# A change to a kernel

A Trainium2 kernel in Tile. Each change is traced through the code before it is run; then its result is given, and at the end why.

## The inputs

From the reference program:

~~~python
kernel_name = 'mk_seq_postln_d1_jaxref_r4_3487b8'
~~~

The reference program's inputs, by name, type and shape:

~~~text
L0_attn_x: float32 [8, 512, 256]
L0_attn_c_attn_w: float32 [768, 256]
L0_attn_c_attn_b: float32 [768]
L0_attn_q2l_w: float32 [32, 16]
L0_attn_q2l_b: float32 [32]
L0_attn_kv2l_w: float32 [32, 16]
L0_attn_kv2l_b: float32 [32]
L0_attn_l2o_w: float32 [16, 32]
L0_attn_l2o_b: float32 [16]
L0_attn_wqk_w: float32 [32, 32]
L0_attn_wqk_b: float32 [32]
L0_attn_cproj_w: float32 [256, 256]
L0_attn_cproj_b: float32 [256]
L0_ffn_norm_g: float32 [256]
L0_ffn_norm_b: float32 [256]
L0_ffn_slot_g: float32 [256]
L0_ffn_slot_b: float32 [256]
L0_ffn_scale: float32 [1]
L0_ffn_slot_embeds: float32 [16, 64, 256]
L0_ffn_Wg: float32 [16, 256, 512]
L0_ffn_bg: float32 [16, 512]
L0_ffn_Wu: float32 [16, 256, 512]
L0_ffn_bu: float32 [16, 512]
L0_ffn_Wd: float32 [16, 512, 256]
L0_ffn_bd: float32 [16, 256]
~~~

## The kernel

This version passes the check below. Parts that the changes do not touch are left out, as marked.

~~~python
import math
from contextlib import ExitStack
import numpy as np
import concourse.bass as bass
import concourse.tile as tile
from concourse import mybir
from concourse.masks import make_identity
from concourse._compat import with_exitstack
F32 = mybir.dt.float32
F32R = mybir.dt.float32r
BF16 = mybir.dt.bfloat16
FP16 = mybir.dt.float16
AF = mybir.ActivationFunctionType
ALU = mybir.AluOpType
AX = mybir.AxisListType
PSUM = bass.MemoryType.PSUM
DRAM = bass.MemoryType.DRAM
P = 128
T = 512
C = 256
H = 16
HD = 16
L = 32
E = 16
S = 64
F = 512
NS = E * S
NB = T // P
EPS = 1e-5
SCALE = L ** -0.5
# ... lines 31 to 59 stand in the diff
@with_exitstack
def tile_block(ctx: ExitStack, tc: tile.TileContext, a, out):
    nc = tc.nc
    x_in = a["x"]
    B = x_in.shape[0]
# ... lines 65 to 71 stand in the diff
    def ps(shape, name, tag="m"):
        return pp.tile(shape, F32, tag=tag, name=name)
    def big(shape, name, dt=F32):
        return mp.tile(shape, dt, "c16", name)
    def split(hi, lo, src, lo_eng=None):
        nc.scalar.copy(hi, src)
        (lo_eng or nc.vector).tensor_tensor(lo, src, hi.bitcast(F32), ALU.subtract)
    def mm3(o, a_hl, b_hl, first, last):
        (ah, al), (bh, bl) = a_hl, b_hl
        nc.tensor.matmul(o, ah, bh, start=first, stop=False)
        nc.tensor.matmul(o, ah, bl, start=False, stop=False)
        nc.tensor.matmul(o, al, bh, start=False, stop=last)
    def layernorm_stats(src, n):
        mv = cp.tile([P, NB, 2], F32, "lnmv")
        for i in range(n):
            st = cp.tile([P, 6], F32, "lnst")
            nc.vector.bn_stats(st, src[:, i, :])
            nc.vector.bn_aggr(mv[:, i, :], st)
        rs = cp.tile([P, NB], F32, "lnrs")
        nc.gpsimd.tensor_scalar(rs[:, :n], mv[:, :n, 1], EPS, None, ALU.add)
        nc.gpsimd.tensor_tensor(rs[:, :n], rs[:, :n], neghalf[:, :n], ALU.pow)
        return mv, rs
    def normalise(dst, src, n, mv, rs):
        for i in range(n):
            nc.vector.tensor_scalar(
                dst[:, i, :], src[:, i, :], mv[:, i, 0:1], rs[:, i : i + 1], ALU.subtract, ALU.mult
            )
    def turned(src, hl, cc, tag="m"):
        pt = ps([P, T], "turn", tag)
        for n in range(NB):
# ... lines 102 to 108 stand in the diff
        nc.sync.dma_start(xt, x_in[b].rearrange("(n p) c -> p n c", p=P))
        seq.setdefault(b, {})["xt"] = xt
    load(0)
    ident = cp.tile([P, P], F32, "ident")
    make_identity(nc, ident)
    neghalf = cp.tile([P, 8], F32, "neghalf")
    nc.gpsimd.memset(neghalf, -0.5)
    tmp = big([P, 4224], "setup")
    used = [0]
    def part(t, off, shape):
        v = t[: shape[0], off : off + math.prod(shape[1:])]
        names = "abcd"[: len(shape) - 1]
        if len(names) > 1:
            sizes = {k: n for k, n in zip(names[1:], shape[2:])}
            v = v.rearrange(f"p ({' '.join(names)}) -> p {' '.join(names)}", **sizes)
        return v
# ... lines 125 to 139 left out
    bm64 = small(a["bm64"], [P, 4], nc.scalar)
    wqk = small(a["wqk_w"], [L, L], nc.scalar)
    Jm = small(a["j"], [P, P], nc.scalar)
    cb = take([P, 6])
    nc.sync.dma_start(cb, a["c_attn_b"].rearrange("(n p) -> p n", p=P), allow_slow_non_contiguous=True)
    l2o = small(a["l2o_w"], [HD, L], nc.sync)
    kvb = small(col("kv2l_b"), [L, 1], nc.sync)
# ... lines 147 to 169 stand in the diff
    qb_c = cp.tile([P, 4], F32, "qb_c")
    kb_c = cp.tile([P, 4], F32, "kb_c")
    wqkb_c = cp.tile([P, 1], F32, "wqkb_c")
    g_b = cp.tile([P, C], F32, "g_b")
    b_b = cp.tile([P, C], F32, "b_b")
    bg_c = cp.tile([P, E * 4], F32, "bg_c")
    bu_c = cp.tile([P, E * 4], F32, "bu_c")
    identb = cp.tile([P, P], BF16, "identb")
    maskb = cp.tile([P, P], BF16, "maskb")
    def repeated(src, k, outer, n, inner=1):
# ... lines 180 to 183 left out
        pt = ps([P, n], "prod")
        nc.tensor.matmul(pt, lhsT, rhs, start=True, stop=True)
# ... lines 186 to 208 left out
    for dst, BD, base in ((wk, BDk, 2), (wq, BDq, 0)):
        for cc in range(2):
# ... lines 211 to 226 left out
    pt = ps([P, 8], "bias")
# ... lines 228 to 238 left out
    pt = ps([P, L], "prod")
# ... lines 240 to 242 left out
    M1 = take([P, P])
    nc.vector.tensor_tensor(
        M1.rearrange("p (h l) -> p h l", h=4),
        wr.unsqueeze(1).to_broadcast([P, 4, L]),
        bm64.unsqueeze(2).to_broadcast([P, 4, L]),
        ALU.mult,
    )
    pt = ps([P, P + 1], "m2p")
    nc.tensor.matmul(pt[:, :P], Jm, M1, start=True, stop=True)
    we = take([L, 4, 2, 16])
    nc.vector.tensor_copy(we, halves(i32).unsqueeze(1).to_broadcast([L, 4, 2, 16]))
# ... lines 254 to 260 stand in the diff
    l2oT = take([L, HD])
    nc.vector.tensor_copy(l2oT, pt)
    g_rep = product(kv_t, l2oT, HD)
    BDg = take([P, P])
    nc.vector.tensor_tensor(
        BDg.rearrange("p (h n) -> p h n", n=HD),
        g_rep.unsqueeze(1).to_broadcast([P, 8, HD]),
        bm16.unsqueeze(2).to_broadcast([P, 8, HD]),
        ALU.mult,
    )
    for cc in range(2):
        pt = ps([P, C], "wvp", "s2")
        for hf in range(2):
            nc.tensor.matmul(
# ... lines 275 to 284 stand in the diff
        out=maskb, in_=maskb, pattern=[[-1, P]], compare_op=ALU.is_ge, fill=NEG, base=0, channel_multiplier=1
    )
    def output_weights():
        l2oT8 = repeated(l2oT, L, 8, HD)
        i16 = repeated(ident[:HD, :HD], HD, 8, HD)
        pt = ps([P, 2], "cvp")
        for hf in range(2):
# ... lines 292 to 297 left out
        woT = mp.tile([P, 2, C], F32, "c2", "woT")
        for cc in range(2):
            pt = ps([P, C], "cpp")
            for n in range(2):
                nc.tensor.transpose(pt[:, n * P : (n + 1) * P], cproj[:, n, cc * P : (cc + 1) * P], ident)
            nc.vector.tensor_copy(woT[:, cc, :], pt)
            split(wo[0][:, cc, :], wo[1][:, cc, :], woT[:, cc, :])
        pt = ps([P, C], "bop")
        for cc in range(2):
            nc.tensor.matmul(
                pt, cv[:, cc : cc + 1].to_broadcast([P, P]), woT[:, cc, :], start=(cc == 0), stop=(cc == 1)
# ... lines 309 to 337 stand in the diff
                blk = slice(n * P, (n + 1) * P)
                for cc in range(2):
                    mm3(pt[:, i, :], [t[:, cc, blk] for t in xT], [t[:, cc, :] for t in wv], cc == 0, cc == 1)
            ns = slice(n2 * 2, n2 * 2 + 2)
            v1, v2, v3 = (V[:, b % 2, ns, :, i * HD : (i + 1) * HD] for i in range(3))
            pt = pt.rearrange("p n (h d) -> p n h d", d=HD)
# ... lines 344 to 411 stand in the diff
            nc.tensor.matmul(pr, M2, st["s"], start=True, stop=False)
            nc.tensor.matmul(pr, M1, st["c"], start=False, stop=True)
            nc.scalar.activation(o[:, 0, :], pr, AF.Identity, bias=wqkb_c)
# ... lines 415 to 438 stand in the diff
                nc.tensor.matmul(
                    pt[:, i, :], Q3[0:96, h0 + i, qb * P : (qb + 1) * P], K3[0:96, h0 + i, :n], start=True, stop=False
                )
# ... lines 442 to 465 stand in the diff
    outs = {}
    def pass2(g, h):
        st = {}
        def block(k):
            Q3, K3 = stack(g)
            if k == 0:
                st["pr"] = mp.tile([P, 1280], F32, "c5", "pr")
            pr = st["pr"]
# ... lines 474 to 499 stand in the diff
            eng.tensor_tensor(pt[:, 1, :], pr, pt[:, 0, :], ALU.subtract)
            probs[g, h] = (pt[:, 0, :], pt[:, 1, :])
        yield lambda: block(0)
# ... lines 503 to 576 stand in the diff
                for cc in range(2):
                    mm3(pt[:, i, :], [t[:, cc, blk] for t in yT], [t[:, cc, :] for t in wo], cc == 0, cc == 1)
            nc.vector.tensor_tensor(xb[:, n2 * 2 : n2 * 2 + 2, :], pt, xb[:, n2 * 2 : n2 * 2 + 2, :], ALU.add)
# ... lines 580 to 595 stand in the diff
            nc.sync.dma_start(v["g"], a["slot_g"].partition_broadcast(P))
            nc.sync.dma_start(v["b"], a["slot_b"].partition_broadcast(P))
            nc.sync.dma_start(v["s"], a["scale"].partition_broadcast(P))
            nc.sync.dma_start(g_b, a["norm_g"].partition_broadcast(P))
            nc.sync.dma_start(b_b, a["norm_b"].partition_broadcast(P))
            for dst, name in ((bg_c, "bg"), (bu_c, "bu")):
                t = mp.tile([E * 4, P], F32, "c2", "bs")
                nc.sync.dma_start(t, a[name].rearrange("e (n f) -> (e n) f", f=P))
                pt = ps([P, E * 4], name + "_p")
                nc.tensor.transpose(pt, t, ident[: E * 4, : E * 4])
                nc.vector.tensor_copy(dst, pt)
        yield first
        def pair(k):
            sr = mp.tile([P, 2, C], F32, "c2", "sr")
            rows = a["slot_embeds"].rearrange("e s d -> (e s) d").rearrange("(n p) d -> p n d", p=P)
            nc.sync.dma_start(sr, rows[:, 2 * k : 2 * k + 2, :])
            mv, rs = layernorm_stats(sr, 2)
            normalise(sr, sr, 2, mv, rs)
# ... lines 614 to 785 stand in the diff
    def hidden(e, d, s, f):
        pts = []
        for w, tag in ((d[0], "s1"), (d[1], "s2")):
            pt = ps([P, NT], "gup", tag)
            for cc in range(2):
                mm3(pt, [t[:, cc, f * P : (f + 1) * P] for t in w], [t[:, cc, :] for t in s], cc == 0, cc == 1)
            pts.append(pt)
        g = mp.tile([P, NT], F32, "c2", "g")
# ... lines 794 to 796 left out
        h = mp.tile([P, 2, NT], F32R, "c5", "h")
        split(h[:, 0, :], h[:, 1, :], g)
        return h
    def result(e, d, bd, h, tb):
# ... lines 801 to 803 left out
        pt = ps([P, C], "eop", ("m", "m", "qk", "pv")[tb])
# ... lines 805 to 808 left out
                [t[:, f, :] for t in d[2]],
                f == 0,
                f == 3,
            )
        o = (e % 2) * S
        for i in range(2):
            nc.vector.tensor_tensor(
# ... lines 816 to 823 stand in the diff
        if e + 1 < E:
# ... lines 825 to 849 stand in the diff
    for k in range(AHEAD):
        weights_for(k)
    for k in range(NB * B):
        b, n = divmod(k, NB)
        if k + AHEAD < NB * B:
            weights_for(k + AHEAD)
        if n == 1 and b + 1 < B:
            rows[b + 1] = rows_of(b + 1)
        es, x1 = ecs.pop(k)
# ... lines 859 to 865 stand in the diff
        x1 = x1.unsqueeze(1)
        mv, rs = layernorm_stats(x1, 1)
        normalise(x1, x1, 1, mv, rs)
        nc.sync.dma_start(out[b].rearrange("(n p) c -> p n c", p=P)[:, n, :], x1[:, 0, :])
_ATTN = ["x", "c_attn_w", "c_attn_b", "q2l_w", "q2l_b", "kv2l_w", "kv2l_b", "l2o_w", "l2o_b", "wqk_w", "wqk_b",
         "cproj_w", "cproj_b"]
_FFN = ["norm_g", "norm_b", "slot_g", "slot_b", "scale", "slot_embeds", "Wg", "bg", "Wu", "bu", "Wd", "bd"]
def _shape_constants():
    inv = np.float32(1.0) / np.power(np.float32(10000.0), np.arange(0, L, 2, dtype=np.float32) / np.float32(L))
    fr = np.outer(np.arange(T, dtype=np.float32), inv.astype(np.float32)).astype(np.float32)
    cos = np.tile(np.cos(fr).T, (8, 1)).astype(np.float32)
    sin = np.tile(np.sin(fr).T, (8, 1)).astype(np.float32)
# ... lines 878 to 885 left out
def kernel(**inputs):
# ... lines 887 to 890 left out
    src = {n: inputs[f"L0_attn_{n}"] for n in _ATTN}
# ... lines 892 to 902 left out
~~~

## The check

Each version is built for the chip and then run in the instruction-level simulator with its race detector on. The run must end, and the outputs must be finite and agree with the reference within bounds. A version can fail by a data race, a semaphore race, a deadlock, NaN or inf, wrong values, a read of memory that it has not written, or a refusal by the build. The simulator fills memory that was never written with NaN and refuses most reads of bytes that still belong to an earlier tile. Tile gives a tile its slot at its first write; tiles of one tag take their slots in the order in which the code first writes them, while other ready work may be reordered; a deadlock over slots is found when the kernel is built.

## Change 1, to the kernel above

~~~diff
--- before.py
+++ after.py
@@ -31,29 +31,29 @@
 NEG = -1.0e30
 OFF = (0, 512, 1024, 896)
 VW = 3 * HD + 1
-VF = HD + 1
 SHIFT = 12 * math.log(2.0) / SCALE
-WEIGHTS = ("p", "p", "p", "f")
-LAG = 2
-SLOTS = {"c16": 7, "c5": 6, "c4": 10, "c2": 7}
+WEIGHTS = ("p", "p")
+COMB = "pv"
+SLOTS = {"c16": 5, "c5": 6, "c4": 15, "c2": 14}
 BANKS = {"m": 2, "qk": 1, "s1": 2, "s2": 2, "pv": 1}
+AT = {
+    "load": (-6.0, -5.9), "prologue": (-4.2, -2.6), "project_k": (-2.4, -1.6), "project_q": (-1.6, -1.0),
+    "stack": (-0.9, -0.8), "pass1": (0.1, 1.0), "pass2": (1.35, 2.35), "pv": (2.25, 3.25), "epilogue": (10.4, 11.6),
+    "prepare": (12.0, 12.8), "route": (13.0, 20.6),
+}
 class Bufs:
     def __init__(self, pool, **bufs):
         self.pool, self.bufs = pool, bufs
     def tile(self, shape, dt=F32, tag=None, name=None):
         return self.pool.tile(shape, dt, tag=tag, name=name or tag, bufs=self.bufs.get(tag, 1))
 def merge(streams):
-    live = []
-    for span, steps in streams:
+    order = []
+    for i, ((start, end), steps) in enumerate(streams):
         steps = list(steps)
-        if steps:
-            live.append([span[0], (span[1] - span[0]) / len(steps), steps])
-    while live:
-        s = min(live, key=lambda v: v[0])
-        s[2].pop(0)()
-        s[0] += s[1]
-        if not s[2]:
-            live.remove(s)
+        for k, step in enumerate(steps):
+            order.append((start + (end - start) * k / len(steps), i, k, step))
+    for _, _, _, step in sorted(order, key=lambda v: v[:3]):
+        step()
 def chain(*gens):
     for g in gens:
         yield from g
@@ -65,7 +65,7 @@
     def pool(name, space=None, **bufs):
         kw = {} if space is None else {"space": space}
         return Bufs(ctx.enter_context(tc.tile_pool(name=name, bufs=1, **kw)), **bufs)
-    dp = pool("dp", DRAM, q_d=3, k_d=2)
+    dp = pool("dp", DRAM, q_d=4, k_d=3)
     pp = pool("pp", PSUM, **BANKS)
     cp = pool("cp", nm=2, nr=2, mx=2, rz=2, ys=1, lnmv=3, lnst=3, lnrs=3, nms=2, sums=2, rz1=3, mn=2)
     mp = pool("mp", **SLOTS)
@@ -102,7 +102,10 @@
             nc.tensor.transpose(pt[:, n * P : (n + 1) * P], src[:, n, cc * P : (cc + 1) * P], ident)
         split(hl[0][:, cc, :], hl[1][:, cc, :], pt)
     x1_d = [dp.tile([P, NB, C], F32, f"x1_{b}") for b in range(B)]
-    ec_d = [dp.tile([NB, P, 8, P], F32, f"ec_{b}") for b in range(B)]
+    lg_d = [dp.tile([P, NB, 8, P], F32, f"lg_{b}") for b in range(B)]
+    mx_d = [dp.tile([NB, P], F32, f"mx_{b}") for b in range(B)]
+    sl_d = [dp.tile([P, 4, 2, B, S], F32, f"sl_{q}") for q in range(4)]
+    se_d = dp.tile([8, P, 2, 2, P], F32, "se_d")
     seq = {}
     def load(b):
         xt = mp.tile([P, NB, C], F32, "c4", "xt")
@@ -147,23 +150,23 @@
     q2b = small(col("q2l_b"), [L, 1], nc.sync)
     wqb = small(col("wqk_b"), [L, 1], nc.sync)
     l2ob = small(col("l2o_b"), [HD, 1], nc.sync)
-    misc = big([P, 3584], "misc", F32R)
+    misc = big([P, 2560], "misc", F32R)
     def keep(src, off):
         dst = part(misc, off, list(src.shape)).bitcast(F32)
         nc.sync.dma_start(dst, src)
         return dst
-    tabs = []
-    for name in ("cos", "sin"):
-        t = mp.tile([P, T], F32, "c2", name)
-        nc.sync.dma_start(t, a[name])
-        tabs.append(t)
-    cosT, sinT = (keep(t, 2048 + i * T) for i, t in enumerate(tabs))
+    tables = big([P, 1024 + NB * H * VW], "tables")
+    cosT, sinT = (part(tables, i * T, [P, T]) for i in range(2))
+    V = part(tables, 1024, [P, NB * H * VW]).bitcast(BF16)
+    V = V.rearrange("p (b n h w) -> p b n h w", b=2, n=NB, h=H)
+    for i, name in enumerate(("cos", "sin")):
+        nc.sync.dma_start((cosT, sinT)[i], a[name])
     cproj = mp.tile([P, 2, C], F32, "c2", "cproj")
     nc.sync.dma_start(cproj, a["cproj_w"].rearrange("(n p) c -> p n c", p=P))
     cpb = small(a["cproj_b"].partition_broadcast(P), [P, C], nc.sync)
     wv = [part(misc, i * 512, [P, 2, C]) for i in range(2)]
     wo = [part(misc, 1024 + i * 512, [P, 2, C]) for i in range(2)]
-    bo_b = part(misc, 3328, [P, C]).bitcast(F32)
+    bo_b = part(misc, 2304, [P, C]).bitcast(F32)
     wqkt = big([P, 2, 2, 2, 2 * C], "wqkt", F32R)
     wq = [wqkt[:, 0, i] for i in range(2)]
     wk = [wqkt[:, 1, i] for i in range(2)]
@@ -254,7 +257,7 @@
     nc.tensor.matmul(pt[:, P:], we.rearrange("k h e i -> k (h e i)"), wqb, start=True, stop=True)
     M2 = take([P, P])
     nc.vector.tensor_copy(M2, pt[:, :P])
-    M1, M2 = keep(M1, 3072), keep(M2, 3200)
+    M1, M2 = keep(M1, 2048), keep(M2, 2176)
     nc.vector.tensor_copy(wqkb_c, pt[:, P:])
     pt = ps([L, HD], "l2op")
     nc.tensor.transpose(pt, l2o, ident[:HD, :HD])
@@ -275,10 +278,7 @@
                 pt[:, hf * P : (hf + 1) * P], cw[:, 4 + hf, cc * P : (cc + 1) * P], BDg, start=True, stop=True
             )
         split(wv[0][:, cc, :], wv[1][:, cc, :], pt)
-    V = big([P, 2, NB, H, VW], "V", BF16)
-    VFt = cp.tile([P, 2, NB, 4, VF], F32, "VF")
     nc.gpsimd.memset(V[:, :, :, :, VW - 1 :], 1.0)
-    nc.gpsimd.memset(VFt[:, :, :, :, HD:], 1.0)
     make_identity(nc, identb)
     nc.gpsimd.memset(maskb, 0.0)
     nc.gpsimd.affine_select(
@@ -309,29 +309,27 @@
             )
         bo = mp.tile([P, C], F32, "c2", "bo")
         nc.vector.tensor_tensor(bo, pt, cpb, ALU.add)
-        keep(bo, 3328)
-    G = 4 * B
+        keep(bo, 2304)
+    G = 8 * B
     stacks = []
     def stack(g):
-        while len(stacks) <= g:
-            k = len(stacks)
-            if k < 3:
-                t = big([98, 2, 4, T], "qk", F32R)
-                nc.gpsimd.memset(t[96:98, 1].bitcast(F32), 1.0)
-                stacks.append((t[:, 0], t[:, 1]))
-            else:
-                stacks.append(stacks[k - 3])
-        return stacks[g]
+        k = g % 4
+        if k % 2 == 0 and k == len(stacks):
+            t = big([98, 2, 2, 2, T], "qk", F32R)
+            for i in range(2):
+                nc.gpsimd.memset(t[96:98, i, 1].bitcast(F32), 1.0)
+                stacks.append((t[:, i, 0], t[:, i, 1]))
+        return stacks[k]
     def prologue(b):
-        s = seq[b]
         def turn(cc):
+            s = seq[b]
             if cc == 0:
                 s["xT"] = [mp.tile([P, 2, T], F32R, "c4", "xT") for i in range(2)]
             turned(s["xt"], s["xT"], cc)
         yield lambda: turn(0)
         yield lambda: turn(1)
         def values(n2):
-            xT = s["xT"]
+            xT = seq[b]["xT"]
             pt = ps([P, 2, C], "vp")
             for i in range(2):
                 n = n2 * 2 + i
@@ -344,68 +342,59 @@
             res = mp.tile([P, 2, H, HD], F32, "c2", "vr")
             nc.scalar.copy(v1, pt)
             nc.vector.tensor_tensor(res, pt, v1, ALU.subtract)
-            for h in range(4):
-                if WEIGHTS[h] == "f":
-                    nc.scalar.copy(VFt[:, b % 2, ns, :, :HD], pt[:, :, h::4, :])
             nc.scalar.copy(v2, res)
             nc.gpsimd.tensor_tensor(v3, res, v2, ALU.subtract)
         yield lambda: values(0)
         yield lambda: values(1)
-    kd = {}
+    kd, qd = {}, {}
     def project_k(g):
-        b, j = divmod(g, 4)
+        b, j = divmod(g, 8)
         st = {}
-        def latent(e, cc):
-            if cc == 0:
-                st["pt"] = ps([P, T], "kp", "qk")
-            pt = st["pt"]
-            jj = (j // 2) * 2 + e
-            mm3(
-                pt,
-                [t[:, cc, jj * P : (jj + 1) * P] for t in wk],
-                [t[:, cc, :] for t in seq[b]["xT"]],
-                cc == 0,
-                cc == 1,
-            )
-            if cc == 1:
-                for n, tab in (("c", cosT), ("s", sinT)):
-                    st[n, e] = mp.tile([P, T], F32, "c2", "rk")
-                    nc.vector.scalar_tensor_tensor(
-                        st[n, e], pt, kb_c[:, jj : jj + 1], tab, ALU.add, ALU.mult
-                    )
+        def latent(e):
+            pt = ps([P, T], "kp", "qk")
+            jj = (j // 4) * 2 + e
+            for cc in range(2):
+                mm3(
+                    pt,
+                    [t[:, cc, jj * P : (jj + 1) * P] for t in wk],
+                    [t[:, cc, :] for t in seq[b]["xT"]],
+                    cc == 0,
+                    cc == 1,
+                )
+            for n, tab in (("c", cosT), ("s", sinT)):
+                st[n, e] = mp.tile([P, T], F32, "c2", "rk")
+                nc.vector.scalar_tensor_tensor(st[n, e], pt, kb_c[:, jj : jj + 1], tab, ALU.add, ALU.mult)
         def rotate(e):
             if e == 0:
-                kd[g] = kd[g + 1] = dp.tile([2, 2, L // 2, 8, T], F32, "k_d")
+                kd[g // 4] = dp.tile([2, 2, L // 2, 8, T], F32, "k_d")
             c, s = st["c", e], st["s", 1 - e]
-            nc.gpsimd.tensor_tensor(c, c, s, ALU.add if e else ALU.subtract)
+            nc.vector.tensor_tensor(c, c, s, ALU.add if e else ALU.subtract)
             o = mp.tile([P, 2, T], F32R, "c4", "khl")
             nc.scalar.copy(o[:, 0, :], c)
             nc.gpsimd.tensor_tensor(o[:, 1, :], c, o[:, 0, :].bitcast(F32), ALU.subtract)
             for i in range(2):
-                nc.sync.dma_start(kd[g][i, e].rearrange("f h t -> h f t"), o[:, i, :].bitcast(F32))
-        for e in range(2):
-            for cc in range(2):
-                yield lambda v=(e, cc): latent(*v)
+                nc.sync.dma_start(kd[g // 4][i, e].rearrange("f h t -> h f t"), o[:, i, :].bitcast(F32))
+        yield lambda: latent(0)
+        yield lambda: latent(1)
         yield lambda: rotate(0)
         yield lambda: rotate(1)
     def project_q(g):
-        b, j = divmod(g, 4)
+        b, j = divmod(g, 8)
+        j //= 2
         st = {}
-        def latent(cc):
-            if cc == 0:
-                st["pt"] = ps([P, T], "qp", "qk")
-            pt = st["pt"]
-            mm3(
-                pt,
-                [t[:, cc, j * P : (j + 1) * P] for t in wq],
-                [t[:, cc, :] for t in seq[b]["xT"]],
-                cc == 0,
-                cc == 1,
-            )
-            if cc == 1:
-                for n, tab in (("s", sinT), ("c", cosT)):
-                    st[n] = mp.tile([P, T], F32, "c2", "rq")
-                    nc.vector.scalar_tensor_tensor(st[n], pt, qb_c[:, j : j + 1], tab, ALU.add, ALU.mult)
+        def latent():
+            pt = ps([P, T], "qp", "qk")
+            for cc in range(2):
+                mm3(
+                    pt,
+                    [t[:, cc, j * P : (j + 1) * P] for t in wq],
+                    [t[:, cc, :] for t in seq[b]["xT"]],
+                    cc == 0,
+                    cc == 1,
+                )
+            for n, tab in (("s", sinT), ("c", cosT)):
+                st[n] = mp.tile([P, T], F32, "c2", "rq")
+                nc.vector.scalar_tensor_tensor(st[n], pt, qb_c[:, j : j + 1], tab, ALU.add, ALU.mult)
         def rotate():
             pr = ps([P, T], "rope")
             o = mp.tile([P, 2, T], F32R, "c4", "qhl")
@@ -415,24 +404,26 @@
             nc.vector.scalar_tensor_tensor(
                 o[:, 1, :], pr, wqkb_c, o[:, 0, :].bitcast(F32), ALU.add, ALU.subtract
             )
-            d = dp.tile([2, L, 4, T], F32, "q_d")
+            d = qd[g // 2] = dp.tile([2, L, 4, T], F32, "q_d")
             for i in range(2):
                 nc.sync.dma_start(d[i].rearrange("l h t -> h l t"), o[:, i, :].bitcast(F32))
-            Q3, K3 = stack(g)
-            k = kd.pop(g)[:, :, :, (g % 2) * 4 : (g % 2) * 4 + 4, :].rearrange("i e f h t -> (i e f) h t")
-            nc.sync.dma_start(K3[0:32].bitcast(F32), k[0:32])
-            nc.sync.dma_start(K3[32:96].bitcast(F32), k)
-            nc.sync.dma_start(Q3[0:64].bitcast(F32), d.rearrange("i l h t -> (i l) h t"))
-            nc.sync.dma_start(Q3[64:96].bitcast(F32), d[0])
-        yield lambda: latent(0)
-        yield lambda: latent(1)
+        yield latent
         yield rotate
+    def fill(g):
+        Q3, K3 = stack(g)
+        h = (g % 4) * 2
+        k = kd[g // 4][:, :, :, h : h + 2, :].rearrange("i e f h t -> (i e f) h t")
+        q = qd[g // 2][:, :, h % 4 : h % 4 + 2, :].rearrange("i l h t -> (i l) h t")
+        nc.sync.dma_start(K3[0:32].bitcast(F32), k[0:32])
+        nc.sync.dma_start(K3[32:96].bitcast(F32), k)
+        nc.sync.dma_start(Q3[0:64].bitcast(F32), q)
+        nc.sync.dma_start(Q3[64:96].bitcast(F32), q[0:32])
     def pass1(g):
         st = {}
         def block(qb, h0, nh):
             Q3, K3 = stack(g)
             if "mx" not in st:
-                st["mx"] = cp.tile([P, 4, NB], F32, "mx")
+                st["mx"] = cp.tile([P, 2, NB], F32, "mx")
             n = (qb + 1) * P
             pt = ps([P, nh, n], "s1", "s1")
             for i in range(nh):
@@ -442,24 +433,24 @@
                 nc.tensor.matmul(pt[:, i, qb * P :], identb, maskb, start=False, stop=True)
             nc.vector.tensor_reduce(st["mx"][:, h0 : h0 + nh, qb], pt, AX.X, ALU.max)
         for qb in range(NB):
-            nh = (4, 2, 1, 1)[qb]
-            for h0 in range(0, 4, nh):
+            nh = (2, 2, 1, 1)[qb]
+            for h0 in range(0, 2, nh):
                 yield lambda v=(qb, h0, nh): block(*v)
         def finish():
             mx = st["mx"]
-            nm = cp.tile([P, 2, 4, NB], F32R, "nm")
+            nm = cp.tile([P, 2, 2, NB], F32R, "nm")
             nc.vector.tensor_scalar(mx, mx, -1.0, SHIFT, ALU.mult, ALU.add)
             nc.vector.tensor_copy(nm[:, 0], mx)
             nc.vector.tensor_tensor(nm[:, 1], mx, nm[:, 0].bitcast(F32), ALU.subtract)
-            pt = ps([32, P], "nmp")
+            pt = ps([16, P], "nmp")
             nc.tensor.transpose(pt, nm.rearrange("p i h q -> p (i h q)").bitcast(F32), ident)
-            nr = cp.tile([32, P], F32R, "nr")
+            nr = cp.tile([16, P], F32R, "nr")
             nc.vector.tensor_copy(nr, pt)
             Q3, _ = stack(g)
             for i in range(2):
                 nc.sync.dma_start(
                     Q3[96 + i : 97 + i].rearrange("o h (q t) -> o (h q) t", t=P).bitcast(F32),
-                    nr[i * 16 : (i + 1) * 16, :].bitcast(F32),
+                    nr[i * 8 : (i + 1) * 8, :].bitcast(F32),
                 )
         yield finish
     probs = {}
@@ -474,26 +465,11 @@
             n = (512, 512, 256)[k]
             pt = ps([P, n], "s2", "s2")
             for kb, o in (((0, pt),), ((1, pt[:, :384]), (3, pt[:, 384:])) if k == 1 else (), ((2, pt),))[k]:
-                nc.tensor.matmul(o, K3[:, h, kb * P : (kb + 1) * P], Q3[:, h, kb * P :], start=True, stop=True)
+                nc.tensor.matmul(o, K3[:, h, kb * P : (kb + 1) * P], Q3[:, h, kb * P :], start=True, stop=False)
+                nc.tensor.matmul(o[:, :P], maskb, identb, start=False, stop=True)
             nc.scalar.activation(pr[:, k * 512 : k * 512 + n], pt, AF.Exp, scale=SCALE)
         def finish():
             pr = st["pr"]
-            for blk in (
-                pr[:, : 2 * T].rearrange("p (a b) -> p a b", a=2)[:, :, :P],
-                pr[:, OFF[3] : OFF[3] + 2 * P].rearrange("p (a b) -> p a b", a=2),
-            ):
-                nc.gpsimd.affine_select(
-                    out=blk,
-                    in_=blk,
-                    pattern=[[0, 2], [1, P]],
-                    compare_op=ALU.is_ge,
-                    fill=0.0,
-                    base=0,
-                    channel_multiplier=-1,
-                )
-            if WEIGHTS[h] == "f":
-                probs[g, h] = (pr,)
-                return
             pt = mp.tile([P, 2, 1280], FP16, "c5", "phl")
             nc.scalar.copy(pt[:, 0, :], pr)
             eng = nc.vector if WEIGHTS[h] == "v" else nc.gpsimd
@@ -503,74 +479,56 @@
         yield lambda: block(1)
         yield lambda: (block(2), finish())
     def pv(g, h):
-        b, j = divmod(g, 4)
-        i = h % 2
-        fs = [WEIGHTS[h - i + k] == "f" for k in range(2)]
-        w = [VF if f else VW for f in fs]
-        o0 = (0, w[0])[i]
+        b, j = divmod(g, 8)
         def block(qb):
-            if "y" not in seq[b]:
-                seq[b]["y"] = mp.tile([P, NB, C], F32, "c4", "y")
-            y = seq[b]["y"]
-            if i == 0 and qb == 0:
-                outs[g, h // 2] = ps([P, NB, w[0] + w[1]], "pv", "pv")
-            po = outs[g, h // 2]
+            s = seq[b]
+            if "y" not in s:
+                s["y"] = mp.tile([P, NB, C], F32, "c4", "y")
+            if h == 0 and qb == 0:
+                outs[g] = ps([P, NB, 2, VW], "pv", "pv")
+            po = outs[g]
             parts = probs[g, h]
             for kb in range(qb + 1):
                 o = OFF[kb] + (qb - kb) * P
-                v = VFt[:, b % 2, kb, j, :] if fs[i] else V[:, b % 2, kb, j * 4 + h, :]
                 for t in parts:
                     nc.tensor.matmul(
-                        po[:, qb, o0 : o0 + w[i]],
+                        po[:, qb, h, :],
                         t[:, o : o + P],
-                        v,
+                        V[:, b % 2, kb, j * 2 + h, :],
                         start=(kb == 0 and t is parts[0]),
                         stop=(kb == qb and t is parts[-1]),
                     )
-            if qb == NB - 1:
-                del probs[g, h]
-            if i == 1 and qb == NB - 1:
-                del outs[g, h // 2]
-                rz = cp.tile([P, 2, NB], F32, "rz")
-                c0 = (j * 4 + h - 1) * HD
-                if fs[0] == fs[1]:
-                    sets = [(slice(0, 2), po.rearrange("p q (h d) -> p q h d", h=2), w[0])]
-                else:
-                    sets = [
-                        (slice(0, 1), po[:, :, : w[0]].unsqueeze(2), w[0]),
-                        (slice(1, 2), po[:, :, w[0] :].unsqueeze(2), w[1]),
-                    ]
-                for hs, o, wd in sets:
-                    n = hs.stop - hs.start
-                    nc.vector.reciprocal(rz[:, hs, :].rearrange("p h q -> p q h"), o[:, :, :, wd - 1])
-                    if wd == VW:
-                        ys = cp.tile([P, NB, 2, HD], F32, "ys")
-                        src = ys[:, :, :n, :]
-                        nc.vector.tensor_reduce(
-                            src, o[:, :, :, : 3 * HD].rearrange("p q h (i d) -> p q h d i", d=HD), AX.X, ALU.add
-                        )
-                    else:
-                        src = o[:, :, :, :HD]
-                    nc.vector.tensor_tensor(
-                        y[:, :, c0 + hs.start * HD : c0 + hs.stop * HD].rearrange("p q (h d) -> p q h d", d=HD),
-                        src,
-                        rz[:, hs, :].rearrange("p h q -> p q h").unsqueeze(3).to_broadcast([P, NB, n, HD]),
-                        ALU.mult,
-                    )
-        for qb in range(NB):
+        def finish():
+            po, y = outs.pop(g), seq[b]["y"]
+            del probs[g, 0], probs[g, 1]
+            rz = cp.tile([P, NB, 2], F32, "rz")
+            nc.vector.reciprocal(rz, po[:, :, :, VW - 1])
+            ys = cp.tile([P, NB, 2, HD], F32, "ys")
+            nc.vector.tensor_reduce(
+                ys, po[:, :, :, : 3 * HD].rearrange("p q h (i d) -> p q h d i", d=HD), AX.X, ALU.add
+            )
+            nc.vector.tensor_tensor(
+                y[:, :, j * 2 * HD : (j + 1) * 2 * HD].rearrange("p q (h d) -> p q h d", d=HD),
+                ys,
+                rz.unsqueeze(3).to_broadcast([P, NB, 2, HD]),
+                ALU.mult,
+            )
+        for qb in range(NB - 1):
             yield lambda qb=qb: block(qb)
+        yield lambda: (block(NB - 1), finish() if h else None)
     def epilogue(b):
-        s = seq[b]
-        xb = s["xt"]
         yT = []
         def turn(cc):
+            s = seq[b]
             if cc == 0:
+                xb = s["xt"]
                 nc.gpsimd.tensor_tensor(xb, xb, bo_b.unsqueeze(1).to_broadcast([P, NB, C]), ALU.add)
                 yT.extend(mp.tile([P, 2, T], F32R, "c4", "yT") for i in range(2))
             turned(s["y"], yT, cc)
         yield lambda: turn(0)
         yield lambda: turn(1)
         def outproj(n2):
+            xb = seq[b]["xt"]
             pt = ps([P, 2, C], "op")
             for i in range(2):
                 blk = slice((n2 * 2 + i) * P, (n2 * 2 + i + 1) * P)
@@ -580,16 +538,14 @@
         yield lambda: outproj(0)
         yield lambda: outproj(1)
         def norm():
+            xb = seq[b]["xt"]
             mv, rs = layernorm_stats(xb, NB)
             normalise(xb, xb, NB, mv, rs)
             nc.sync.dma_start(x1_d[b], xb)
         yield norm
-    se = []
     def slot_prep():
         v = {}
         def first():
-            t = big([P, 2, 2, NS], "se", F32R)
-            se.extend(t[:, i] for i in range(2))
             gs = mp.tile([P, 2, C], F32, "c2", "gs")
             v["g"], v["b"] = gs[:, 0, :], gs[:, 1, :]
             v["s"] = cp.tile([P, 1], F32, "sc_c")
@@ -614,172 +570,156 @@
             nc.gpsimd.tensor_tensor(sr, sr, v["g"].unsqueeze(1).to_broadcast([P, 2, C]), ALU.mult)
             nc.gpsimd.tensor_tensor(sr, sr, v["b"].unsqueeze(1).to_broadcast([P, 2, C]), ALU.add)
             nc.vector.tensor_scalar(sr, sr, v["s"], None, ALU.mult)
-            pt = ps([P, 2, 2 * P], "sep")
-            for dc in range(2):
-                for i in range(2):
-                    nc.tensor.transpose(pt[:, dc, i * P : (i + 1) * P], sr[:, i, dc * P : (dc + 1) * P], ident)
-            sl = slice(k * 2 * P, (k + 1) * 2 * P)
-            split(se[0][:, :, sl], se[1][:, :, sl], pt)
+            pt = ps([P, 2, 2, P], "sep")
+            for i in range(2):
+                for dc in range(2):
+                    nc.tensor.transpose(pt[:, i, dc, :], sr[:, i, dc * P : (dc + 1) * P], ident)
+            sh = mp.tile([P, 2, 2, 2, P], F32R, "c4", "seh")
+            split(sh[:, :, 0], sh[:, :, 1], pt)
+            for i in range(2):
+                nc.sync.dma_start(se_d[2 * k + i], sh[:, i].bitcast(F32))
         for k in range(4):
             yield lambda k=k: pair(k)
-    merge([((0, 1), prologue(0))])
-    for g in range(G + 3):
-        b, j = divmod(g, 4)
-        streams = []
-        if 0 <= g - 2 < G:
-            streams.append(((0.0, 1.0), chain(*(pass2(g - 2, h) for h in range(4)))))
-        if g < G:
-            streams.append(((0.0, 0.5), chain(project_k(g) if g % 2 == 0 else (), project_q(g))))
-        if g == 0:
-            streams.append(((0.5, 1.0), [output_weights]))
-        if j == 3 and b + 1 < B:
-            load(b + 1)
-            streams.append(((0.5, 1.0), prologue(b + 1)))
-        if 0 <= g - 1 < G:
-            streams.append(((0.1, 0.75), pass1(g - 1)))
-        if 0 <= g - 3 < G:
-            streams.append(((0.0, 0.5), chain(*(pv(g - 3, h) for h in range(4 - LAG, 4)))))
-            if (g - 3) % 4 == 3:
-                streams.append(((0.5, 1.0), epilogue((g - 3) // 4)))
-        if 0 <= g - 2 < G:
-            streams.append(((0.5, 1.0), chain(*(pv(g - 2, h) for h in range(4 - LAG)))))
-        if g == 3:
-            streams.append(((0.0, 1.0), slot_prep()))
-        merge(streams)
-    slots = [None] * 4
     def prepare(b):
-        r = {}
         def norm():
-            x1 = mp.tile([P, NB, C], F32, "c4", "xn")
-            nc.sync.dma_start(x1, x1_d[b])
+            s = seq[b]
+            x1 = s["xt"]
+            xn = s["xn"] = mp.tile([P, NB, C], F32, "c4", "xn")
             mv, rs = layernorm_stats(x1, NB)
-            normalise(x1, x1, NB, mv, rs)
-            nc.gpsimd.tensor_tensor(x1, x1, g_b.unsqueeze(1).to_broadcast([P, NB, C]), ALU.mult)
-            nc.gpsimd.tensor_tensor(x1, x1, b_b.unsqueeze(1).to_broadcast([P, NB, C]), ALU.add)
-            r["xh"] = [mp.tile([P, NB, C], F32R, "c4", "xh") for i in range(2)]
-            split(r["xh"][0], r["xh"][1], x1, nc.gpsimd)
-            r["xn"] = x1
-            r["xT"] = [mp.tile([P, 2, T], F32R, "c4", "xnT") for i in range(2)]
-        return r, [norm, lambda: turned(r["xn"], r["xT"], 0, "m"), lambda: turned(r["xn"], r["xT"], 1, "m")]
-    def route(b, r):
+            normalise(xn, x1, NB, mv, rs)
+            nc.gpsimd.tensor_tensor(xn, xn, g_b.unsqueeze(1).to_broadcast([P, NB, C]), ALU.mult)
+            nc.gpsimd.tensor_tensor(xn, xn, b_b.unsqueeze(1).to_broadcast([P, NB, C]), ALU.add)
+            s["xh"] = [mp.tile([P, NB, C], F32R, "c4", "xh") for i in range(2)]
+            split(s["xh"][0], s["xh"][1], xn, nc.gpsimd)
+            s["xnT"] = [mp.tile([P, 2, T], F32R, "c4", "xnT") for i in range(2)]
+        yield norm
+        for cc in range(2):
+            yield lambda cc=cc: turned(seq[b]["xn"], seq[b]["xnT"], cc)
+    def route(b):
         st = {}
-        eds, exs = {}, {}
+        eds, exs, ses = {}, {}, {}
+        def slot_rows(sc):
+            ses[sc] = mp.tile([P, 2, 2, P], F32R, "c2", "se")
+            nc.sync.dma_start(ses[sc].bitcast(F32), se_d[sc])
         def logits(sc):
             if sc == 0:
-                st["lt"] = big([P, 8, T], "lt")
                 st["rm"] = mp.tile([P, T], F32, "c2", "rm")
                 st["nms"] = cp.tile([P, 8], F32, "nms")
                 st["sums"] = cp.tile([P, 8], F32, "sums")
-            lt, rm, nms, sums = (st[k] for k in ("lt", "rm", "nms", "sums"))
-            pt = ps([P, T], "lp", "s1" if sc % 3 else "qk")
+                slot_rows(0)
+                slot_rows(1)
+            if sc + 2 < 8:
+                slot_rows(sc + 2)
+            rm, nms, sums = (st[k] for k in ("rm", "nms", "sums"))
+            pt = ps([P, T], "lp", "qk")
+            sr = ses.pop(sc)
             for cc in range(2):
-                mm3(
-                    pt,
-                    [t[:, cc, sc * P : (sc + 1) * P] for t in se],
-                    [t[:, cc, :] for t in r["xT"]],
-                    cc == 0,
-                    cc == 1,
-                )
+                mm3(pt, [sr[:, i, cc, :] for i in range(2)], [t[:, cc, :] for t in seq[b]["xnT"]], cc == 0, cc == 1)
+            lt = mp.tile([P, T], F32, "c2", "lt")
+            nc.scalar.copy(lt, pt)
             nc.vector.tensor_reduce(nms[:, sc : sc + 1], pt, AX.X, ALU.max, negate=True)
-            nc.scalar.copy(lt[:, sc, :], pt)
-            if sc == 0:
-                nc.vector.tensor_copy(rm, pt)
-            else:
-                nc.vector.tensor_tensor(rm, pt, rm, ALU.max)
+            nc.sync.dma_start(lg_d[b][:, :, sc, :], lt.rearrange("p (n t) -> p n t", t=P))
+            if sc:
+                nc.vector.tensor_tensor(rm, lt, st["lt0"] if sc == 1 else rm, ALU.max)
+            st["lt0"] = lt
             ex = exs[sc] = mp.tile([P, T], F32, "c2", "ex")
-            nc.scalar.activation(ex, lt[:, sc, :], AF.Exp, bias=nms[:, sc : sc + 1], accum_out=sums[:, sc : sc + 1])
+            nc.scalar.activation(ex, lt, AF.Exp, bias=nms[:, sc : sc + 1], accum_out=sums[:, sc : sc + 1])
             rz = cp.tile([P, 1], F32, "rz1")
             nc.vector.reciprocal(rz, sums[:, sc : sc + 1])
             nc.vector.tensor_scalar(ex, ex, rz, None, ALU.mult)
         def turn(sc):
             if sc % 2 == 0:
-                eds[sc // 2] = [mp.tile([P, NB, 2 * P], F32R, "c5", "ed") for i in range(2)]
+                eds[sc // 2] = [mp.tile([P, NB, 2 * P], F32R, "c4", "ed") for i in range(2)]
             ed, ex = eds[sc // 2], exs.pop(sc)
-            pt = ps([P, NB, P], "edp", "s2")
+            pt = ps([P, NB, P], "edp")
             for n in range(NB):
                 nc.tensor.transpose(pt[:, n, :], ex[:, n * P : (n + 1) * P], ident)
             sl = slice((sc % 2) * P, (sc % 2 + 1) * P)
             split(ed[0][:, :, sl], ed[1][:, :, sl], pt)
         def gather(q):
             ed = eds.pop(q)
-            pt = ps([P, 2, 2 * P], "slp", "pv")
+            pt = ps([P, 2, 2 * P], "slp")
             for dc in range(2):
                 for n in range(NB):
                     mm3(
                         pt[:, dc, :],
-                        [t[:, n, dc * P : (dc + 1) * P] for t in r["xh"]],
+                        [t[:, n, dc * P : (dc + 1) * P] for t in seq[b]["xh"]],
                         [t[:, n, :] for t in ed],
                         n == 0,
                         n == NB - 1,
                     )
-            if slots[q] is None:
-                slots[q] = big([P, 2, 4, B, S], "slots")
-            nc.scalar.copy(slots[q][:, :, :, b, :], pt.rearrange("p c (e s) -> p c e s", s=S))
+            so = mp.tile([P, 4, 2, S], F32, "c2", "so")
+            nc.scalar.copy(so.rearrange("p e c s -> p c e s"), pt.rearrange("p c (e s) -> p c e s", s=S))
+            nc.sync.dma_start(sl_d[q][:, :, :, b, :], so)
+        for sc in range(8 + 3):
+            if sc < 8:
+                yield lambda sc=sc: logits(sc)
+            if 0 <= sc - 2 < 8:
+                yield lambda sc=sc: turn(sc - 2)
+            if sc >= 4 and sc % 2 == 0:
+                yield lambda sc=sc: gather((sc - 4) // 2)
         def greatest():
-            rm = st["rm"]
             pt = ps([P, NB, P], "rmp")
             for n in range(NB):
-                nc.tensor.transpose(pt[:, n, :], rm[:, n * P : (n + 1) * P], ident)
+                nc.tensor.transpose(pt[:, n, :], st["rm"][:, n * P : (n + 1) * P], ident)
             mn = cp.tile([P, NB], F32, "mn")
             nc.vector.tensor_reduce(mn, pt, AX.X, ALU.max)
-            pt = ps([P, T], "bcp")
-            for n in range(NB):
-                nc.tensor.matmul(
-                    pt[:, n * P : (n + 1) * P], mn[:, n : n + 1].to_broadcast([P, P]), ident, start=True, stop=True
-                )
-            nc.scalar.copy(rm, pt)
-        def weights(h):
-            lt, rm = st["lt"], st["rm"]
-            sl = slice(h * 4, (h + 1) * 4)
-            for sc in range(h * 4, h * 4 + 4):
-                nc.gpsimd.tensor_tensor(lt[:, sc, :], lt[:, sc, :], rm, ALU.subtract)
-            nc.scalar.activation(lt[:, sl, :], lt[:, sl, :], AF.Exp)
-            for n in range(NB):
-                nc.sync.dma_start(ec_d[b][n][:, sl, :], lt[:, sl, n * P : (n + 1) * P])
-        main = []
-        for sc in range(8 + 3):
-            if sc < 8:
-                main.append(lambda sc=sc: logits(sc))
-            if 0 <= sc - 2 < 8:
-                main.append(lambda sc=sc: turn(sc - 2))
-            if sc >= 4 and sc % 2 == 0:
-                main.append(lambda sc=sc: gather((sc - 4) // 2))
-        return main, [greatest, lambda: weights(0), lambda: weights(1)]
-    r, first = prepare(0)
-    merge([((0, 1), first)])
-    rest = []
+            pt = ps([NB, P], "mnp")
+            nc.tensor.transpose(pt, mn, ident)
+            mr = cp.tile([NB, P], F32, "mr")
+            nc.vector.tensor_copy(mr, pt)
+            nc.sync.dma_start(mx_d[b], mr)
+        yield greatest
+    streams = []
+    def add(name, at, *steps):
+        start, end = AT[name]
+        streams.append(((at + start, at + end), chain(*steps)))
     for b in range(B):
-        main, after = route(b, r)
-        streams = [((0, 1), main), ((0, 0.4), rest)]
-        if b + 1 < B:
-            r, nxt = prepare(b + 1)
-            streams.append(((0.3, 1.0), nxt))
-        merge(streams)
-        rest = after
-    merge([((0, 1), rest)])
+        at = 8 * b
+        if b:
+            add("load", at, [lambda b=b: load(b)])
+        add("prologue", at, prologue(b))
+        add("epilogue", at, epilogue(b))
+        add("prepare", at, prepare(b))
+        add("route", at, route(b))
+    streams.append(((0.5, 1.5), [output_weights]))
+    streams.append(((3.0, 7.0), slot_prep()))
+    for g in range(G):
+        if g % 4 == 0:
+            add("project_k", g, project_k(g))
+        if g % 2 == 0:
+            add("project_q", g, project_q(g))
+        add("stack", g, [lambda g=g: fill(g)])
+        add("pass1", g, pass1(g))
+        add("pass2", g, pass2(g, 0), pass2(g, 1))
+        add("pv", g, pv(g, 0), pv(g, 1))
+    merge(streams)
     NT = B * S
     eo = [None] * 4
     raw = {}
     def fetch(e):
-        t = big([P, 3, 2 * F], "raw")
-        for i, (name, n) in enumerate((("Wg", 2), ("Wu", 2), ("Wd", 4))):
-            nc.sync.dma_start(
-                t[:, i, :].rearrange("p (n f) -> p n f", n=n), a[name][e].rearrange("(n p) f -> p n f", p=P)
-            )
-        raw[e] = t
+        raw[e] = []
+        for name, n in (("Wg", 2), ("Wu", 2), ("Wd", 4)):
+            t = mp.tile([P, 2 * F], F32, "c4", "raw")
+            nc.sync.dma_start(t.rearrange("p (n f) -> p n f", n=n), a[name][e].rearrange("(n p) f -> p n f", p=P))
+            raw[e].append(t)
+    def fetch_slots(e):
+        t = mp.tile([P, 2, NT], F32, "c4", "sraw")
+        nc.sync.dma_start(t, sl_d[e // 4][:, e % 4].rearrange("p c b s -> p c (b s)"))
+        raw[e].append(t)
     shl = []
     def weights_of(e):
         t = raw.pop(e)
         d = []
         for i, n in enumerate((2, 2, 4)):
             hl = [mp.tile([P, 2 * F], F32R, "c4", "w") for k in range(2)]
-            split(hl[0], hl[1], t[:, i, :], nc.gpsimd)
+            split(hl[0], hl[1], t[i], nc.gpsimd)
             d.append([v.rearrange("p (n f) -> p n f", n=n) for v in hl])
         if not shl:
             v = big([P, 2, 2, 2, NT], "shl", F32R)
             shl.extend(v[:, i] for i in range(2))
         s = [shl[e % 2][:, k] for k in range(2)]
-        split(s[0], s[1], slots[e // 4][:, :, e % 4].rearrange("p c b s -> p c (b s)"), nc.gpsimd)
+        split(s[0], s[1], t[3], nc.gpsimd)
         bd = mp.tile([P, C], F32, "c2", "bd")
         nc.sync.dma_start(bd, a["bd"][e].partition_broadcast(P))
         return d, s, bd
@@ -816,8 +756,10 @@
                 dst[o : o + S, 2 * tb + i, :], pt[i * S : (i + 1) * S, :], bd[i * S : (i + 1) * S, :], ALU.add
             )
     fetch(0)
+    fetch_slots(0)
     nxt = weights_of(0)
     fetch(1)
+    fetch_slots(1)
     for e in range(E):
         d, s, bd = nxt
         h = [hidden(e, d, s, f) for f in range(4)]
@@ -825,25 +767,33 @@
             nxt = weights_of(e + 1)
             if e + 2 < E:
                 fetch(e + 2)
+                fetch_slots(e + 2)
         for tb in range(NT // P):
             result(e, d, bd, h, tb)
     def rows_of(b):
-        t = big([P, 2, 8, C + 2], "os", F32R)
-        nc.gpsimd.memset(t[:, 0, :, C:].bitcast(F32), 1.0)
-        nc.gpsimd.memset(t[:, 1, :, C:].bitcast(F32), 0.0)
+        r = []
         for q in range(4):
-            sl = slice(2 * q, 2 * q + 2)
-            split(t[:, 0, sl, :C], t[:, 1, sl, :C], eo[q][:, :, b, :], nc.gpsimd)
-        return t
+            t = mp.tile([P, 2, 2, C + 2], F32R, "c4", "os")
+            nc.gpsimd.memset(t[:, 0, :, C:].bitcast(F32), 1.0)
+            nc.gpsimd.memset(t[:, 1, :, C:].bitcast(F32), 0.0)
+            split(t[:, 0, :, :C], t[:, 1, :, :C], eo[q][:, :, b, :], nc.gpsimd)
+            r.append(t)
+        return r
     ecs = {}
+    bms = {}
     def weights_for(k):
         b, n = divmod(k, NB)
         ec = mp.tile([P, 8, P], F32, "c5", "ec")
-        nc.sync.dma_start(ec, ec_d[b][n])
+        nc.sync.dma_start(ec, lg_d[b][:, n])
+        if n == 0:
+            bms[b] = mp.tile([P, NB, P], F32, "c2", "bm")
+            nc.sync.dma_start(bms[b], mx_d[b].partition_broadcast(P))
         x1 = mp.tile([P, C], F32, "c2", "x1")
         nc.sync.dma_start(x1, x1_d[b][:, n, :])
+        nc.vector.tensor_tensor(ec, ec, bms[b][:, n].unsqueeze(1).to_broadcast([P, 8, P]), ALU.subtract)
+        nc.scalar.activation(ec, ec, AF.Exp)
         es = [mp.tile([P, 8, P], F32R, "c4", "es") for i in range(2)]
-        split(es[0], es[1], ec)
+        split(es[0], es[1], ec, nc.vector if COMB[k % len(COMB)] == "v" else nc.gpsimd)
         ecs[k] = es, x1
     AHEAD = 3
     rows = {0: rows_of(0)}
@@ -859,7 +809,7 @@
         o = rows[b]
         pt = ps([P, C + 2], "fop", ("m", "s1", "s2")[k % 3])
         for sc in range(8):
-            mm3(pt, [t[:, sc, :] for t in es], [o[:, i, sc, :] for i in range(2)], sc == 0, sc == 7)
+            mm3(pt, [t[:, sc, :] for t in es], [o[sc // 2][:, i, sc % 2, :] for i in range(2)], sc == 0, sc == 7)
         rz = cp.tile([P, 1], F32, "rz1")
         nc.vector.reciprocal(rz, pt[:, C : C + 1])
         nc.vector.scalar_tensor_tensor(x1, pt[:, :C], rz, x1, ALU.mult, ALU.add)
~~~

### Trace

1. Hunks in order.
- Constants: `WEIGHTS` has 2 entries; `SLOTS` goes from c16 7, c5 6, c4 10, c2 7 to 5, 6, 15, 14; `AT` is new.
- `merge` sorts every step by time.
- `dp`: q_d 4, k_d 3, plus new DRAM tiles lg, mx, sl, se.
- `misc` shrinks to 2560; cos, sin and V share `tables`; M1, M2 and bo move.
- `VFt` is gone.
- Groups hold 2 heads (G = 8B), and stacks hold two groups each.
- k/q projection is one step per bank, and `fill` is split off.
- pass1, pass2 and pv use two heads, and the causal mask becomes a matmul.
- Slot embeddings, logits, row maxima and slots go through DRAM.
- FFN raws and `os` rows move to c4.

2. SBUF size, near the limit.
- c16 is set by `tmp`, 4224*4 = 16896; `tables` is (1024+3136)*4 = 16640. 5*16896 = 84480.
- c5: 6*5120 = 30720. c4 is set by `os`, 2*2*258*4 = 4128; 15*4128 = 61920. c2: 14*2048 = 28672. Sum 205792.
- cp, printed tiles: constants 3712, ln 288, nm 128, nr 1024, mx 64, rz 64, ys 512, nms and sums 128, rz1 96, mn 64, mr 512, sc_c 32, giving 6624.
- New total: 212416 against about 212,800.
- The old version: 118272+30720+40960+14336 = 204288, plus cp of about 8480 with VFt 2176, giving 212768. Any unseen cp tiles would be common to both. The new total is 352 lower, so it fits.

3. `misc`: wv 0..1024, wo 1024..2048, M1 2048..2176, M2 2176..2304, bo 2304..2560. These are disjoint and end at 2560. V: 3136 fp32 words are 6272 bf16 = 2*4*16*49. This closes.

4. c16 count. setup, misc, tables, wqkt and qk0 (fill(0) at -0.9) make five. qk1 is created by fill(2) at 1.1. Is `tmp` still read then? `output_weights` is one step at 0.5, and no printed later step reads a `take` part, so the slot frees. In the FFN, shl plus four eo make five.

5. Head indices. `kd[g//4]` holds 8 heads, and h = (g%4)*2 picks two. For g=5: j=5, jj = 2+e, h=2, which is heads 10, 11. q: `j //= 2` gives block 2 for g=4, and `h % 4` = 2 for g=5 gives heads 10, 11. V uses j*2+h = 10, 11. y columns are 160..192. All agree. K rows: 0:32 is hi and 32:96 is hi then lo; Q rows are hi, lo, hi. The pairing is kept.

6. Rows 96:98. The K side is memset in `stack` for both i. The Q side is written by pass1's finish: nm [P,2,2,4] transposes to 16 rows, and i*8..(i+1)*8 holds (h q), matching the view `o (h q) t`. finish is traced at g+0.87 and pass2 at g+1.35. Refill of the same stack is at g+3.1, and pass2's last step is at g+2.18. The order is sound.

7. Mask in pass2. `matmul(o[:, :P], maskb, identb)` yields maskb.T. pass1 adds maskb over (query, key) with the scores, so the transpose fits (key, query). The diagonal block is the first P columns for each kb. For k=1, kb=3 has start=True in the same bank as kb=1. The PSUM page of the Trainium skill says this clears the bank's bits but not its data; kb=1 has already received its mask, so nothing is lost. exp of about -1.8e29 is 0. This replaces both affine_selects.

8. pv. po is 4*2*49*4 = 1568 B, one bank. Each (qb, h) group completes before the next starts. `outs[g]` opens at g+2.25 and finishes at g+3.125; the next opens at g+3.25. The single pv bank suffices. probs (g,0) exists from g+1.68 and (g,1) from g+2.18, before its first read at g+2.75. c5 holds about two phl and a pr, under 6.

9. Trace order of a batch. load -6, prologue -4.2..-3.0, project_k -2.4..-1.8, project_q -1.6 and -1.3, fill -0.9. The last pv finish is at 10.125, before epilogue at 10.4; its norm is at 11.36, before prepare at 12.0. V of b-2 is last read near 8b-5.9, and values(b) starts at 8b-3.4. Nothing reads a dictionary key early.

10. c4 with 15 slots: can live tiles exceed it?
- xt lives -6..12 (3 for phases 2..4, else 2).
- xT pair -4.2..4.4; y 2.25..10.64; yT 10.4..11.12.
- xh pair 12..19.88; xnT 12.27..18.07; ed pairs 14.09..15.90, 15.53..17.70, 17.34..19.15, 18.79..19.88.
- Phase 2.79..3.12: 3+2+1+2+2+4 = 14. Phase 4.0: xt 3, xT 4, y 1, xn 1, xh 2 = 11. Phase 1.34..1.70: 13.
- It stays within 15.

11. c2 with 14: route holds se 3, lt 1 or 2, ex 3, rm 1; rk adds up to 4 and rq 2 at other phases. At L2 (13.72) the count is about 10. `lt0` is read only at sc == 1. slot_prep ends at 6.2, before route at 13.

12. DRAM routes. se_d[2k+i] is written from sh[:, i] with dims (hl, dc, p) and read as sr[:, i, cc]. lg_d is written at [:, :, sc, :] and read at [:, n] as (p, sc, t). mx_d is the transpose of mn, so bm[:, n, t] is that token's maximum, and it is subtracted before Exp. `rm` first appears at sc=1 as max(lt1, lt0). sl_d is written (e, c, s) at b and read [:, e%4] as (c, b s). Every read follows its write in code, and Tile draws these dependences.

13. FFN c4: during `weights_of(e+1)`, two Wd pieces of e, four raws and six new w make 12. After `fetch(e+2)` it is again 12. t[3] exists because fetch_slots follows each fetch.

14. Combine c4: `weights_for(k+3)` makes four es pairs, 8; rows[b] 4; rows_of(b+1) 4 at n==1. That is 16 against 15. Is there a cycle? At k=1 the last `os` tile waits for es(1), read by the k=1 matmuls. Those need es(1), rows[0] and a PSUM slot freed by earlier work; es(1) was written earlier, and none of these need rows[1]. Other ready work may be scheduled past the blocked write. At k=2 es(5) likewise waits for es(2), whose readers need rows[0]. At k=4 rows[0] is free. This costs a stall, not a cycle.

15. Operand legality. GpSimd gets only SBUF operands, the rotation split, xn, raws, os and ec among them. The PSUM evacuations in logits, turn, gather and greatest are on Scalar or Vector. logits' PSUM tile is read by both, which Tile serialises per bank. Tags m 2, qk 1, s1 2, s2 2, pv 1 make 8 banks, and each non-pv tile is consumed in the step that makes it. `mx_d[b].partition_broadcast(P)` on a two-dimensional DRAM tile is new; the printed lines do not show its definition, and the use is ordinary.

16. Weighing. No certain fault was found. The riskiest new point is the 16-over-15 demand in the combine phase, closed by `o = rows[b]`: the waiting reader uses the old rows only. Next are the about 400 spare bytes of SBUF, closed against the passing version's larger total. The forecast is a pass, with slot deadlock as the main residual.

Verdict before the run: it passes the check (chance of passing: 85 in 100).

### Result

The version passed the check.

## Why change 1 passed

A near version deadlocked:

~~~text
DeadlockException: Deadlock detected!
Tile lp_2578 (needed by I-2579, InstMatmult from kernel.py::81) is waiting for a slot of tag 'qk' of pool 'pp' (bufs=1); all of that tag's slots are held by kp_2553.
If the tiles on a line above must be live at the same time, raise bufs= for their tag or give some of them another tag.
  line 857, in kernel: with tile.TileContext(nc, schedule_with_timeline_sim=True) as tc:
~~~

From that version to this one:

~~~diff
--- before.py
+++ after.py
@@ -351,22 +351,18 @@
         b, j = divmod(g, 8)
         st = {}
-        def latent(e, cc):
-            if cc == 0:
-                st["pt"] = ps([P, T], "kp", "qk")
-            pt = st["pt"]
+        def latent(e):
+            pt = ps([P, T], "kp", "qk")
             jj = (j // 4) * 2 + e
-            mm3(
-                pt,
-                [t[:, cc, jj * P : (jj + 1) * P] for t in wk],
-                [t[:, cc, :] for t in seq[b]["xT"]],
-                cc == 0,
-                cc == 1,
-            )
-            if cc == 1:
-                for n, tab in (("c", cosT), ("s", sinT)):
-                    st[n, e] = mp.tile([P, T], F32, "c2", "rk")
-                    nc.vector.scalar_tensor_tensor(
-                        st[n, e], pt, kb_c[:, jj : jj + 1], tab, ALU.add, ALU.mult
-                    )
+            for cc in range(2):
+                mm3(
+                    pt,
+                    [t[:, cc, jj * P : (jj + 1) * P] for t in wk],
+                    [t[:, cc, :] for t in seq[b]["xT"]],
+                    cc == 0,
+                    cc == 1,
+                )
+            for n, tab in (("c", cosT), ("s", sinT)):
+                st[n, e] = mp.tile([P, T], F32, "c2", "rk")
+                nc.vector.scalar_tensor_tensor(st[n, e], pt, kb_c[:, jj : jj + 1], tab, ALU.add, ALU.mult)
         def rotate(e):
             if e == 0:
@@ -379,7 +375,6 @@
             for i in range(2):
                 nc.sync.dma_start(kd[g // 4][i, e].rearrange("f h t -> h f t"), o[:, i, :].bitcast(F32))
-        for e in range(2):
-            for cc in range(2):
-                yield lambda v=(e, cc): latent(*v)
+        yield lambda: latent(0)
+        yield lambda: latent(1)
         yield lambda: rotate(0)
         yield lambda: rotate(1)
@@ -388,19 +383,17 @@
         j //= 2
         st = {}
-        def latent(cc):
-            if cc == 0:
-                st["pt"] = ps([P, T], "qp", "qk")
-            pt = st["pt"]
-            mm3(
-                pt,
-                [t[:, cc, j * P : (j + 1) * P] for t in wq],
-                [t[:, cc, :] for t in seq[b]["xT"]],
-                cc == 0,
-                cc == 1,
-            )
-            if cc == 1:
-                for n, tab in (("s", sinT), ("c", cosT)):
-                    st[n] = mp.tile([P, T], F32, "c2", "rq")
-                    nc.vector.scalar_tensor_tensor(st[n], pt, qb_c[:, j : j + 1], tab, ALU.add, ALU.mult)
+        def latent():
+            pt = ps([P, T], "qp", "qk")
+            for cc in range(2):
+                mm3(
+                    pt,
+                    [t[:, cc, j * P : (j + 1) * P] for t in wq],
+                    [t[:, cc, :] for t in seq[b]["xT"]],
+                    cc == 0,
+                    cc == 1,
+                )
+            for n, tab in (("s", sinT), ("c", cosT)):
+                st[n] = mp.tile([P, T], F32, "c2", "rq")
+                nc.vector.scalar_tensor_tensor(st[n], pt, qb_c[:, j : j + 1], tab, ALU.add, ALU.mult)
         def rotate():
             pr = ps([P, T], "rope")
@@ -415,6 +408,5 @@
             for i in range(2):
                 nc.sync.dma_start(d[i].rearrange("l h t -> h l t"), o[:, i, :].bitcast(F32))
-        yield lambda: latent(0)
-        yield lambda: latent(1)
+        yield latent
         yield rotate
     def fill(g):
~~~

The tag `qk` has one bank, and this change lets its users in different streams overlap: `project_k` and `project_q` of a later batch run beside `route`, where now every `logits` step takes the tag (`pt = ps([P, T], "lp", "qk")`). `merge` sorts all steps by time, so any user that kept its bank across two steps could have another user traced in between. Here `def latent(e):` allocates `kp`, runs both `cc` halves and both `scalar_tensor_tensor` reads in one step; `latent` in `project_q` does the same.

In the near version `kp` was opened at `cc == 0` and finished at `cc == 1`, two separate steps. By hand, project_k(16) (for B of at least 3) starts at 13.6 with six steps, so its second step falls at 13.733. `route(0)` has 21 steps over 13.0 to 20.6, so `logits(2)` falls at 13.724, between them. Its `lp` then needs the bank that `kp` holds, while `kp` is finished only by matmuls and reads traced later. By the code, those reads write `rk` tiles of tag `c2`, whose first writes stand behind that of `lt`, also `c2`, and `lt` is copied from `lp`; so reordering ready work does not open the circle. The message names this pair of tiles, `lp_2578` and `kp_2553`; the exact step is likely, since the ids are not mapped to steps.

The kernel before the change also split `latent`, but it finished its attention loop before routing began, so no `lp` could come between. The rule comes from the message and the stated slot order: tiles of one tag are first written in code order.

On a chip. No chip run of this version is shown, and a pass in the simulator leaves that open.

The trace in hindsight. Step 15 decided it: "each non-pv tile is consumed in the step that makes it" is the property that the near version lacked. The trace stated it in a clause and did not work out the overlap of `project_k` with `route`. Step 8 covers `pv`, the one PSUM tile held across steps, which has its tag to itself among the merged streams; `eop` takes that tag only afterwards.

Step 10's count leaves out `khl`, `qhl` and `seh`; adding a `qhl` to its 14 gives 15, still within the slots. The pass settles that doubt, the 16 over 15 of step 14 and the about 400 spare bytes of step 2, for the build only. Step 15 also rested on an unprinted `partition_broadcast`.

To carry over. When a change interleaves streams that share a one-slot PSUM tag, check that each tile of that tag is allocated, filled and read within one step. Otherwise compute the step times and look for another user of the tag between its first and last step.
